# A change to a kernel

A Trainium2 kernel in raw Bass for eight cores. Each change is traced through the code before it is run; then its result is given, and at the end why.

## The inputs

From the reference program:

~~~python
kernel_name = 'mk_sandwich_d1_jaxref_1024_b5df21'
~~~

The reference program's inputs, by name, type and shape, before any split over the cores:

~~~text
L0_attn_x: float32 [4, 4096, 1024]
L0_attn_w_qkv: float32 [3072, 1024]
L0_attn_b_qkv: float32 [3072]
L0_attn_w_out: float32 [1024, 1024]
L0_attn_b_out: float32 [1024]
L0_attn_omega: float32 [2, 16, 64, 32]
L0_attn_quad_nodes: float32 [2]
L0_attn_quad_weights: float32 [2]
L0_ffn_rail_maker: float32 [4, 64, 16, 16]
L0_ffn_rail_up_proj: float32 [4, 64, 64, 16]
L0_ffn_w_cproj: float32 [1024, 16384]
~~~

## The kernel

This version passes the check below. Parts that the changes do not touch are left out, as marked.

~~~python
import numpy as np
from collections import Counter
from contextlib import ExitStack
import concourse.bass as bass
import concourse.mybir as mybir
from concourse.bass_utils import run_bass_kernel_spmd
F32 = mybir.dt.float32
BF16 = mybir.dt.bfloat16
AF = mybir.ActivationFunctionType
ALU = mybir.AluOpType
AP = bass.AP
B, T, DM = 4, 4096, 1024
NOWN = 2048
DB = 8
EPS = 1e-5
E20 = float(np.exp(np.float32(20.0)))
EM20 = float(np.exp(np.float32(-20.0)))
INV_SQRT32 = float(np.float32(1.0) / np.float32(np.sqrt(np.float32(32.0))))
NSCALE = float(2.0 ** 20)
LN_NS_HALF = float(10.0 * np.log(2.0))
NB, NC = 16, 8
NT = 16
NG = 16
STR = ([(g, tb) for tb in range(4) for g in range(2)]
       + [(g, tb) for g in range(2, NG - 2) for tb in range(4)]
       + [(g, tb) for tb in range(4) for g in range(NG - 2, NG)])
NSTR = len(STR)
LAST = NSTR - 1
NA = 6
SEMS = (
    "din", "deye", "dcst", "dcs2", "dwk0", "dwk1", "dwv0", "dwv1", "dwq", "dwo", "drt", "dbf", "dlo",
    "dxl0", "dxl1", "dxa0", "dxa1", "dao0", "dao1", "dai0", "dai1", "dxt0", "dxt1", "dx10", "dx11", "dl3",
    "dwc00", "dwc01", "dwc10", "dwc11", "dlt", "dxr0", "dxr1", "dxr2", "dxr3", "dout",
    "v_sv", "a_sv", "v_ini", "a_hi", "v_lo", "v_cst", "v_st1", "a_rs1", "v_lnx", "p_tx", "v_tx", "a_tx",
    "p_k", "a_zk", "a_sqk", "p_nk", "v_nk", "a_rnk", "p_mk", "v_znk", "a_fk", "v_fk",
    "p_tk", "v_tk", "p_q", "a_zq", "a_sqq", "p_nq", "v_nq", "a_rnq", "p_bq", "v_znq", "p_mq",
    "a_fq", "v_fq", "p_v", "a_v", "p_S", "a_S", "p_ks", "v_ks", "p_x", "v_A", "p_c", "v_ctx",
    "p_tc", "v_tc", "p_o", "a_o", "v_sh", "v_s2", "a_r2", "v_x1", "v_s3", "a_r3", "v_lt",
    "p_tl", "a_tl", "p_rb", "v_rb", "p_ra", "a_ge", "p_cp", "v_oa", "v_sf", "v_sm", "a_rf", "v_nmf",
    "a_ap", "v_fin",
)
HEADS = ((0, 6), (6, 12), (12, 16))
def p_order(b):
    if b < 0:
        return []
    if b == 0:
        return ([("TX", 0, 0), ("TX", 0, 1), ("K", 0, 0), ("K", 0, 1), ("TX", 1, 0), ("TX", 1, 1),
                 ("K", 1, 0), ("K", 1, 1), ("K", 0, 2), ("K", 0, 3), ("K", 1, 2), ("K", 1, 3)]
                + [("V", 0, 0), ("V", 0, 1), ("V", 1, 0), ("V", 1, 1), ("V", 0, 2), ("V", 0, 3)]
# ... lines 50 to 52 left out
    a, z = b - 1, b - 2
    own, inner, z_in = NC <= b < NB, a >= NC, z >= NC
    if b == NB - 1:
        return ([("K", b, 0), ("TK", a, 0), ("K", b, 1), ("TC", z, 1), ("TK", a, 1), ("K", b, 2),
# ... lines 57 to 109 left out
    if own:
        o += [("Q", b, 3)]
    if inner:
        o += [("C", a, 3), ("C", a, 4), ("O", a, 0), ("C", a, 5), ("O", a, 1)]
    return o
def f_order(b):
    a = b - 1
    own, inner = NC <= b < NB, a >= NC
    o = []
    if b == NB:
        return [("KS", a, 0)]
    if b == 0:
        return [u for h in range(2) for k in range(2)
                for u in (("NK", k, h), ("MK", k, 2 * h), ("MK", k, 2 * h + 1))]
    if b == 1:
        return [("KS", 0, 0)]
    if b == NC:
        return ([("NK", b, 0)] + [("MK", b, u) for u in range(4)] + [("KS", a, 0), ("NQ", b, 0),
                ("BQ", b, 0), ("BQ", b, 1), ("MQ", b, 0), ("MQ", b, 1)])
    if a > NC:
        o += [("BQ", a, 0), ("BQ", a, 1), ("MQ", a, 0), ("MQ", a, 1)]
    if inner:
        o += [("BQ", a, 2), ("BQ", a, 3), ("MQ", a, 2), ("MQ", a, 3)]
    if b < NC:
        o += [("NK", b, 0), ("MK", b, 0), ("MK", b, 1), ("NK", b, 1)]
    elif own:
        o += [("NK", b, 0), ("MK", b, 0), ("MK", b, 1)]
    if b < NB:
        o += [("MK", b, 2), ("MK", b, 3)]
    if b == NB - 1:
        return o + [("NQ", b, 0), ("KS", a, 0), ("BQ", b, 0), ("BQ", b, 1), ("MQ", b, 0), ("MQ", b, 1),
                    ("BQ", b, 2), ("BQ", b, 3), ("MQ", b, 2), ("KS", a, 1), ("MQ", b, 3)]
    if own or a >= 0 and b < NC or inner:
        o += [("KS", a, 0)]
    if inner and own:
        o += [("KS", a, 1)]
    if own:
        o += [("NQ", b, 0)]
    return o
P_USE = [u for b in range(-1, NB + 1) for u in p_order(b)]
F_USE = [u for b in range(NB + 1) for u in f_order(b)]
P_BANK = {u: i % 3 for i, u in enumerate(P_USE)}
F_BANK = {u: i % 2 for i, u in enumerate(F_USE)}
def v_count(b, j):
    if b < 2:
        return 4 * (j // 2) + 2 * b + j % 2 + 1
    return 4 * b + j + 1
def nk_count(b, h):
    return fk_count(b, h) if b < NC else NC + b + 1
def fk_count(b, h):
    return 2 * h + b + 1 if b < 2 else 2 * b + h + 1
def k_count(b, i):
    return 4 * (i // 2) + 2 * b + i % 2 + 1 if b < 2 else 4 * b + i + 1
def build_nc():
    nc = bass.Bass("TRN2", target_bir_lowering=False)
    def dram_in(name, shape):
        return nc.dram_tensor(name, list(shape), F32, kind="ExternalInput")
# ... lines 167 to 184 left out
    y_out = nc.dram_tensor("y_out", [NOWN, DM], F32, kind="ExternalOutput")
    x1_dr = nc.dram_tensor("x1_dr", [NOWN, DM], F32)
    ao_dr = nc.dram_tensor("ao_dr", [NOWN, DM], F32)
    ln3_dr = nc.dram_tensor("ln3_dr", [4 * 128, DM], BF16)
    es = ExitStack()
    with es:
        def sb(n, shp, dt):
            return es.enter_context(nc.sbuf_tensor(n, list(shp), dt))
# ... lines 193 to 202 left out
        onec = sb("onec", (128, 1), BF16)
# ... lines 204 to 228 left out
        rmt_bf = es_rmt.enter_context(nc.sbuf_tensor("rmt_bf", [16, 4096], BF16))
        es_rmt.close()
        xt = [sb("xt0", (128, DM), F32), sb("xt1", (128, DM), F32)]
        ai = [sb("ai0", (128, DM), F32), sb("ai1", (128, DM), F32)]
        lnt = [sb("lnt0", (128, DM), BF16), sb("lnt1", (128, DM), BF16)]
        S = {s: es.enter_context(nc.semaphore("sem_" + s)) for s in SEMS}
        with nc.psum_tensor("psS", [128, 512], F32) as psS, \
             nc.psum_tensor("psX", [128, 1024], F32) as psX, \
             nc.psum_tensor("psF0", [128, 512], F32) as psF0, \
             nc.psum_tensor("psF1", [128, 512], F32) as psF1, \
             nc.psum_tensor("psP0", [128, 512], F32) as psP0, \
             nc.psum_tensor("psP1", [128, 512], F32) as psP1, \
             nc.psum_tensor("psP2", [128, 512], F32) as psP2:
            psF, psP = [psF0, psF1], [psP0, psP1, psP2]
        with nc.psum_tensor("ps_below", [128, 5 * 512], F32), \
             nc.psum_tensor("psPt0", [128, 1024], BF16) as psPt0, \
             nc.psum_tensor("psPt1", [128, 1024], BF16) as psPt1, \
             nc.psum_tensor("psPt2", [128, 1024], BF16) as psPt2:
            psPt = [psPt0, psPt1, psPt2]
        psB = es.enter_context(nc.psum_tensor("psB", [128, 2048], F32))
        psZ = es.enter_context(nc.psum_tensor("psZ", [128, 2048], F32))
        es_attn = ExitStack()
        def sba(n, shp, dt):
            return es_attn.enter_context(nc.sbuf_tensor(n, list(shp), dt))
# ... lines 253 to 256 left out
        with nc.sbuf_tensor("qf_last", [128, 2048], BF16) as qf_last:
# ... lines 258 to 261 left out
        with nc.sbuf_tensor("ao2", [128, 512], F32) as ao2, \
             nc.sbuf_tensor("ao3", [128, 512], F32) as ao3:
# ... lines 264 to 268 left out
        kT = [sba("kT0", (128, 2048), BF16), sba("kT1", (128, 2048), BF16)]
# ... lines 270 to 274 left out
        def sbo(n, shp, dt):
            return es_own.enter_context(nc.sbuf_tensor(n, list(shp), dt))
# ... lines 277 to 289 left out
        def x_buf(b, tt):
            return xt[tt] if b == 1 else xl[tt]
        def q_feat(a):
            return qf if a < NB - 1 else qf_last
        def o_buf(a, j):
            return ao[j] if a == NB - 1 else ao[j % 2]
        es_own.close()
        with nc.sbuf_tensor("rut_bf", [16, 16384], BF16) as rut_bf:
            pass
        with nc.sbuf_tensor("bvo_f", [1, 2 * DM], F32) as bvo_f, \
             nc.sbuf_tensor("bvo_lo", [1, 2 * DM], BF16) as bvo_lo:
            pass
        es_attn.close()
        wc0 = sb("wc0", (128, 8 * 1024), BF16)
        l3 = [sb("l3_%d" % i, (128, 4 * 1024), BF16) for i in range(2)]
        wcb = [wc0, sb("wc1", (128, 8 * 1024), BF16)]
        l3 += [sb("l3_%d" % i, (128, 4 * 1024), BF16) for i in range(2, 4)]
        hb = [sb("h%d" % i, (128, 8 * 512), BF16) for i in range(3)]
        oacc = sb("oacc", (128, 16 * 1024), F32)
        x1t = [xt[0], ai[0], xt[1], ai[1]]
        def tensor_program(t):
            n = Counter()
            heldP, heldF = {}, {}
            def p_bank(use, freed, count):
                assert P_USE[n["P"]] == use
                n["P"] += 1
                k = P_BANK[use]
                if k in heldP:
                    t.wait_ge(S[heldP[k][0]], heldP[k][1])
                heldP[k] = (freed, count)
                return k
            def f_bank(use, freed, count):
                assert F_USE[n["F"]] == use
                n["F"] += 1
                k = F_BANK[use]
                if k in heldF:
                    t.wait_ge(S[heldF[k][0]], heldF[k][1])
                heldF[k] = (freed, count)
                return psF[k]
            def turn(bank, src):
                for db in range(DB):
                    m = t.transpose(psPt[bank][:, db * 128:(db + 1) * 128],
                                    src[:, db * 128:(db + 1) * 128], eye_bf[:, :])
                return m
            def tx(b, tt):
                freed = ("v_tx", 2 * b + tt + 1) if b <= NC + 1 else ("a_tx", 2 * (b - NC - 2) + tt + 1)
                k = p_bank(("TX", b, tt), *freed)
                t.wait_ge(S["v_lnx"], 2 * b + tt + 1)
                turn(k, lnx[tt]).then_inc(S["p_tx"], 1)
            def tk(a, c):
                k = p_bank(("TK", a, c), "v_tk", 2 * (a - NC) + c + 1)
                t.wait_ge(S["v_fk"], fk_count(a, 1))
                turn(k, kT[a % 2][:, c * 1024:c * 1024 + 1024]).then_inc(S["p_tk"], 1)
            def tc(a, c):
                k = p_bank(("TC", a, c), "v_tc", 2 * (a - NC) + c + 1)
                t.wait_ge(S["v_ctx"], 6 * (a - NC) + 3 * c + 3)
                turn(k, ctx[c]).then_inc(S["p_tc"], 1)
            def tl(k):
                bank = p_bank(("TL", 0, k), "a_tl", k + 1)
                t.wait_ge(S["v_lt"], k + 1)
                turn(bank, lnt[k % 2]).then_inc(S["p_tl"], 1)
            def proj(k, w, b, i, jj):
                for db in range(DB):
                    c = db * 1024 + (2 * i + jj) * 128
                    m = t.matmul(psP[k][:, jj * 256:(jj + 1) * 256], w[:, c:c + 128],
                                 AP(xT[b % 2], db * 128, [[2048, 128], [1024, 2], [1, 128]]),
                                 start=(db == 0), stop=(db == DB - 1))
                return m
# ... lines 358 to 372 left out
            def proj_q(b, i, jj):
                if jj == 0:
                    p_bank(("Q", b, i), "a_zq", 4 * (b - NC) + i + 1)
                    if b == NC and i == 0:
                        t.wait_ge(S["dwq"], 16)
                m = proj(P_BANK["Q", b, i], wq_bf, b, i, jj)
                if jj:
                    m.then_inc(S["p_q"], 1)
            def proj_v(b, j, part):
                oh, tt = j // 2, j % 2
                if part == 0:
                    p_bank(("V", b, j), "a_v", v_count(b, j))
                    if b == 0 and tt == 0:
                        t.wait_ge(S["dwv%d" % oh], 16)
                    if b == 0 and j == 0:
                        t.wait_ge(S["a_hi"], 1)
                        t.wait_ge(S["dlo"], 16)
                ps = psP[P_BANK["V", b, j]]
                for db in range(4 * part, 4 * part + 4):
                    t.matmul(ps[:, :], xT[b % 2][:, tt * 1024 + db * 128:tt * 1024 + db * 128 + 128],
                             wv_bf[:, db * 1024 + oh * 512:db * 1024 + oh * 512 + 512],
                             start=(db == 0), stop=False)
                if part:
                    t.matmul(ps[:, :], ones[:, :], biasrows[:, oh * 512:oh * 512 + 512],
                             start=False, stop=True).then_inc(S["p_v"], 1)
            def norm_k(b, h, halves):
                ps = f_bank(("NK", b, h), "v_nk", nk_count(b, h))
                t.wait_ge(S["a_sqk"], fk_count(b, halves[-1]))
                for hf in halves:
                    for tt in range(2):
                        for q in range(4):
                            sc, c = (4 * hf + q) * 256 + tt * 128, 16 * hf + 8 * tt + 2 * q
                            m = t.matmul(ps[:, c:c + 2], sq[:, sc:sc + 128], sel2_bf[:, :],
                                         start=True, stop=True)
                m.then_inc(S["p_nk"], 1)
            def om_k(b, u):
                h, tt = u // 2, u % 2
                ps = f_bank(("MK", b, u), "v_znk", k_count(b, u))
                t.wait_ge(S["a_zk"], k_count(b, 2 * h + 1))
                for q in range(4):
                    jb = 4 * h + q
                    m = t.matmul(ps[:, q * 128:(q + 1) * 128],
                                 zK[:, jb * 256 + tt * 128:jb * 256 + tt * 128 + 128],
                                 omega_bf[:, jb * 128:(jb + 1) * 128], start=True, stop=True)
                m.then_inc(S["p_mk"], 1)
            def norm_q(b):
                ps = f_bank(("NQ", b, 0), "v_nq", b - NC + 1)
                t.wait_ge(S["a_sqq"], 2 * (b - NC) + 2)
                for jb in range(8):
                    g = jb % 4
                    m = t.matmul(ps[32 * g:32 * g + 32, 0:256], selN_bf[:, jb * 32:jb * 32 + 32],
                                 sq[:, jb * 256:(jb + 1) * 256], start=(jb < 4), stop=(jb >= 4),
                                 tile_position=(0, 32 * g), skip_group_check=True)
                m.then_inc(S["p_nq"], 1)
            def spread(ps, rn, i):
                for jj in range(2):
                    jb = 2 * i + jj
                    m = t.matmul(ps[:, jj * 256:(jj + 1) * 256], selT_bf[:, jb * 128:(jb + 1) * 128],
                                 rn[:, :], start=True, stop=True)
                return m
            def spread_q(a, i):
                ps = f_bank(("BQ", a, i), "v_znq", 4 * (a - NC) + i + 1)
                t.wait_ge(S["a_rnq"], a - NC + 1)
                spread(ps, rnQ, i).then_inc(S["p_bq"], 1)
            def om(ps, zn, i):
                for jj in range(2):
                    jb = 2 * i + jj
                    c = (i % 2) * 512 + jj * 256
                    m = t.matmul(ps[:, jj * 256:(jj + 1) * 256], omega_bf[:, jb * 128:(jb + 1) * 128],
                                 zn[:, c:c + 256], start=True, stop=True)
                return m
            def om_q(a, i):
                ps = f_bank(("MQ", a, i), "a_fq", 4 * (a - NC) + i + 1)
                t.wait_ge(S["v_znq"], 4 * (a - NC) + i + 1)
                om(ps, znQ, i).then_inc(S["p_mq"], 1)
            def state(a, c):
                t.wait_ge(S["v_fk"], fk_count(a, 1))
                t.wait_ge(S["a_v"], v_count(a, 3))
                if a >= NC:
                    t.wait_ge(S["a_S"], 1 + 2 * (a - NC) + c)
                for p in range(8):
                    for hh in range(2):
                        kw = {} if hh == 0 else {"tile_position": (0, 64)}
                        kc = c * 1024 + p * 128 + hh * 64
                        vc = c * 1056 + (2 * p + hh) * 66
                        m = t.matmul(psS[hh * 64:hh * 64 + 64, p * 64:p * 64 + 64],
                                     kT[a % 2][:, kc:kc + 64], va[a % 2][:, vc:vc + 64],
                                     start=(a == 0 and c == 0 and p == 0), stop=True,
                                     skip_group_check=True, **kw)
                m.then_inc(S["p_S"], 1)
            def key_sums(a, c, chunks):
                n["ks"] += 1
                ps = f_bank(("KS", a, c), "v_ks", n["ks"])
                t.wait_ge(S["v_fk"], fk_count(a, 1))
                for p in range(8):
                    for cc in chunks:
                        kc = cc * 1024 + p * 128
                        m = t.matmul(ps[:, p:p + 1], kT[a % 2][:, kc:kc + 128], onec[:, :],
                                     start=(cc == chunks[0]), stop=(cc == chunks[-1]))
                m.then_inc(S["p_ks"], 1)
            def scores(a, c, h):
                k = 4 * (a - NC) + 2 * c + h
# ... lines 475 to 478 left out
                for pp in range(4):
                    s0 = (4 * h + pp) * 256 + c * 128
                    k0 = c * 1024 + (4 * h + pp) * 128
                    for hh in range(2):
                        kw = {} if hh == 0 else {"tile_position": (64, 0)}
                        m = t.matmul(psX[:, hh * 512 + pp * 128:hh * 512 + pp * 128 + 128],
                                     kf[hh * 64:hh * 64 + 64, k0:k0 + 128],
                                     q_feat(a)[hh * 64:hh * 64 + 64, s0:s0 + 128],
                                     start=True, stop=True, **kw)
                m.then_inc(S["p_x"], 1)
            def context(a, c, g):
                u = 6 * (a - NC) + 3 * c + g
                ps = psP[p_bank(("C", a, 3 * c + g), "v_ctx", u + 1)]
                t.wait_ge(S["v_A"], 4 * (a - NC) + 2 * c + (1 if g == 0 else 2))
                t.wait_ge(S["a_S"], 1 + 2 * (a - NC) + c)
                t.wait_ge(S["v_ks"], NC + 2 * (a - NC) + c)
                h0, h1 = HEADS[g]
                for p in range(h0 // 2, h1 // 2):
                    o = (2 * p - h0) * 65
                    t.matmul(ps[:, o:o + 130], q_feat(a)[:, p * 256 + c * 128:p * 256 + c * 128 + 128],
                             AP(S_sb, p * 132, [[1056, 128], [66, 2], [1, 65]]), start=True, stop=False)
                    for e in range(2):
                        ca = (p // 4) * 1024 + e * 512 + (p % 4) * 128
                        vc = c * 1056 + (2 * p + e) * 66
                        m = t.matmul(ps[:, o + 65 * e:o + 65 * e + 65], Am[:, ca:ca + 128],
                                     va[a % 2][:, vc:vc + 65], start=False, stop=(e == 1))
                m.then_inc(S["p_c"], 1)
# ... lines 506 to 579 left out
            proj_v(0, 3, 1)
            tx(2, 0)
            proj_v(1, 2, 0)
            proj_v(1, 2, 1)
            tx(2, 1)
            proj_v(1, 3, 0)
            proj_v(1, 3, 1)
            state(0, 0)
            state(0, 1)
            key_sums(0, 0, (0, 1))
            for b in range(2, NC):
                a = b - 1
                for i in range(3):
                    proj_k(b, i, 0)
                    proj_k(b, i, 1)
                proj_k(b, 3, 0)
                norm_k(b, 0, (0,))
                proj_k(b, 3, 1)
                proj_v(b, 0, 0)
# ... lines 599 to 607 left out
                tx(b + 1, 0)
                proj_v(b, 2, 1)
                om_k(b, 2)
                proj_v(b, 3, 0)
                om_k(b, 3)
                proj_v(b, 3, 1)
                tx(b + 1, 1)
                state(a, 0)
                state(a, 1)
                key_sums(a, 0, (0, 1))
            t.wait_ge(S["dcs2"], 16 * 4)
            b, a = NC, NC - 1
            for i in range(4):
                proj_k(b, i, 0)
                proj_k(b, i, 1)
            proj_q(b, 0, 0)
            proj_q(b, 0, 1)
            state(a, 0)
            proj_q(b, 1, 0)
# ... lines 627 to 629 left out
            proj_q(b, 2, 0)
            om_k(b, 1)
            state(a, 1)
            proj_q(b, 2, 1)
            om_k(b, 2)
            proj_q(b, 3, 0)
            proj_q(b, 3, 1)
            om_k(b, 3)
            proj_v(b, 0, 0)
            key_sums(a, 0, (0, 1))
            proj_v(b, 0, 1)
            norm_q(b)
            proj_v(b, 1, 0)
            proj_v(b, 1, 1)
            spread_q(b, 0)
            tx(b + 1, 0)
            proj_v(b, 2, 0)
            spread_q(b, 1)
            proj_v(b, 2, 1)
# ... lines 649 to 831 left out
            def rails_batch(k):
                st, b = k // 2, k % 2
                grp, tb = STR[st]
                c0 = grp * 8 + b * 4
                ps = psZ
                if k == 0:
                    ps = psB
                    t.wait_ge(S["dlt"], 16 * 4)
                    t.wait_ge(S["v_A"], 4 * NC)
                    t.wait_ge(S["a_S"], 1 + 2 * NC - 1)
                    t.wait_ge(S["v_ks"], NC + 2 * NC - 1)
                    t.wait_ge(S["a_fq"], 4 * NC)
                elif k == 1:
                    t.wait_ge(S["v_ctx"], 6 * NC)
                    t.wait_ge(S["v_tc"], 2 * NC)
                    t.wait_ge(S["a_o"], 4 * NC)
                else:
                    t.wait_ge(S["a_ge"], k)
                t.wait_ge(S["a_tl"], n["tl"])
                for rg in range(4):
# ... lines 852 to 858 left out
            def late_tl(k):
                t.wait_ge(S["a_ge"], n["ra"])
                t.wait_ge(S["v_lt"], k + 1)
                turn(0, lnt[k % 2]).then_inc(S["p_tl"], 1)
                n["tl"] = k + 1
            def c_proj(T, halves=(0, 1)):
# ... lines 865 to 904 left out
        def vector_program(v):
            def stats(dst, src, slot):
                v.bn_stats(st6[:, 12 * slot:12 * slot + 6], src[:, 0:512])
                v.bn_stats(st6[:, 12 * slot + 6:12 * slot + 12], src[:, 512:1024])
                v.drain()
                return v.bn_aggr(dst, st6[:, 12 * slot:12 * slot + 12])
            def ln1_stats(b, tt):
                if b == 1:
                    v.wait_ge(S["dxa%d" % tt], 16)
                else:
                    v.wait_ge(S["dxl%d" % tt], 16 * (b if b else 1))
                stats(mv1[:, 2 * tt:2 * tt + 2], x_buf(b, tt), tt).then_inc(S["v_st1"], 1)
            def ln1_apply(b, tt):
                v.wait_ge(S["a_rs1"], b + 1)
                if b:
                    v.wait_ge(S["p_tx"], 2 * (b - 1) + tt + 1)
                v.tensor_scalar(lnx[tt][:, :], x_buf(b, tt)[:, :], mv1[:, 2 * tt:2 * tt + 1],
                                rs1[:, 2 + tt:3 + tt], op0=ALU.subtract,
                                op1=ALU.mult).then_inc(S["v_lnx"], 1)
            def tx(b, tt):
                v.wait_ge(S["p_tx"], 2 * b + tt + 1)
                if b >= 2:
                    v.wait_ge(S["p_v"], v_count(b - 2, 3))
                v.tensor_copy(xT[b % 2][:, tt * 1024:tt * 1024 + 1024],
                              psPt[P_BANK["TX", b, tt]][:, :]).then_inc(S["v_tx"], 1)
            def tk(a, c):
                v.wait_ge(S["p_tk"], 2 * (a - NC) + c + 1)
                if a > NC:
                    v.wait_ge(S["p_x"], 4 * (a - NC))
                v.tensor_copy(kf[:, c * 1024:c * 1024 + 1024],
                              psPt[P_BANK["TK", a, c]][:, :]).then_inc(S["v_tk"], 1)
            def tc(a, c):
                v.wait_ge(S["p_tc"], 2 * (a - NC) + c + 1)
                if a > NC:
                    v.wait_ge(S["p_o"], 4 * (a - 1 - NC) + 2 * c + 2)
                v.tensor_copy(ctxT[c][:, :], psPt[P_BANK["TC", a, c]][:, :]).then_inc(S["v_tc"], 1)
            def norm_k(b, h, halves):
                c = slice(16 * halves[0], 16 * halves[-1] + 16)
                v.wait_ge(S["p_nk"], nk_count(b, h))
                v.tensor_scalar(nrmK[:, c], psF[F_BANK["NK", b, h]][:, c],
                                1e-24, NSCALE, op0=ALU.max, op1=ALU.mult).then_inc(S["v_nk"], 1)
            def norm_q(b):
                v.wait_ge(S["p_nq"], b - NC + 1)
                v.tensor_scalar(nrmQ[:, :], psF[F_BANK["NQ", b, 0]][:, 0:256], 1e-24, NSCALE,
                                op0=ALU.max, op1=ALU.mult).then_inc(S["v_nq"], 1)
            def zn_k(b, u):
                h, tt = u // 2, u % 2
                v.wait_ge(S["p_mk"], k_count(b, u))
                if tt == 0:
                    v.wait_ge(S["a_rnk"], nk_count(b, h))
                    if b or h:
                        v.wait_ge(S["a_fk"], fk_count(b, h) - 1)
                v.tensor_tensor(AP(pk, tt * 512, [[1024, 128], [64, 8], [1, 64]]),
                                AP(psF[F_BANK["MK", b, u]], 0, [[512, 128], [64, 8], [1, 64]]),
                                AP(rnK, 16 * h + 8 * tt, [[32, 128], [1, 8], [0, 64]]),
                                op=ALU.mult).then_inc(S["v_znk"], 1)
            def zn_q(a, i):
                u = 4 * (a - NC) + i
                v.wait_ge(S["p_bq"], u + 1)
                if u >= 2:
                    v.wait_ge(S["p_mq"], u - 1)
                v.tensor_tensor(znQ[:, (i % 2) * 512:(i % 2) * 512 + 512], zQ[:, i * 512:i * 512 + 512],
                                psF[F_BANK["BQ", a, i]][:, :], op=ALU.mult).then_inc(S["v_znq"], 1)
            def feat_k(b, h):
                v.wait_ge(S["a_fk"], fk_count(b, h))
                if h == 0 and b >= 2:
                    v.wait_ge(S["p_S"], 2 * (b - 1))
                    v.wait_ge(S["p_ks"], b - 1 if b - 2 < NC else NC + 2 * (b - 1 - NC))
                v.tensor_scalar(eK[:, :], eK[:, :], E20, EM20, op0=ALU.min, op1=ALU.max)
                v.drain()
                v.tensor_tensor(AP(kT[b % 2], h * 512, [[2048, 128], [1024, 2], [1, 512]]),
                                AP(sK, 0, [[1024, 128], [512, 2], [1, 512]]),
                                AP(eK, 0, [[1024, 128], [512, 2], [1, 512]]),
                                op=ALU.mult).then_inc(S["v_fk"], 1)
            def feat_q(a, i):
                v.wait_ge(S["a_fq"], 4 * (a - NC) + i + 1)
                if NC < a < NB - 1 and i == 0:
                    v.wait_ge(S["p_c"], 6 * (a - NC))
                e = eQ[:, (i % 2) * 512:(i % 2) * 512 + 512]
                s = sQ[:, (i % 2) * 512:(i % 2) * 512 + 512]
                v.tensor_scalar(e, e, E20, EM20, op0=ALU.min, op1=ALU.max)
                v.drain()
                v.tensor_tensor(q_feat(a)[:, i * 512:i * 512 + 512], s, e,
                                op=ALU.mult).then_inc(S["v_fq"], 1)
            def key_sums(a, c, k):
                v.wait_ge(S["p_ks"], k)
                v.tensor_tensor(kc_run[:, :], kc_run[:, :], psF[F_BANK["KS", a, c]][:, 0:8], op=ALU.add)
                v.drain()
                v.tensor_copy(AP(S_sb, 64, [[1056, 64], [132, 8]]), kc_run[0:64, :])
                v.tensor_copy(AP(S_sb, 64 * 1056 + 130, [[1056, 64], [132, 8]]),
                              kc_run[64:128, :]).then_inc(S["v_ks"], 1)
            def mask(a, c, h):
                k = 4 * (a - NC) + 2 * c + h
                v.wait_ge(S["p_x"], k + 1)
                if k >= 2:
                    v.wait_ge(S["p_c"], 6 * (a - NC) + 3 * (c - 1) + (2 if h == 0 else 3))
                v.tensor_tensor(AP(Am, h * 1024, [[2048, 128], [128, 8], [1, 128]]),
                                AP(psX, 0, [[1024, 128], [128, 8], [1, 128]]),
                                AP(tri_bf, 0, [[128, 128], [0, 8], [1, 128]]),
                                op=ALU.mult).then_inc(S["v_A"], 1)
            def context(a, c, g):
                u = 6 * (a - NC) + 3 * c + g
                h0, h1 = HEADS[g]
                nh = h1 - h0
                ps = psP[P_BANK["C", a, 3 * c + g]]
                v.wait_ge(S["p_c"], u + 1)
                if a > NC and g == 0:
                    v.wait_ge(S["p_tc"], 2 * (a - 1 - NC) + c + 1)
                v.tensor_scalar(dnm[:, 0:nh], AP(ps, 64, [[512, 128], [65, nh]]), 1e-6, None, op0=ALU.max)
                v.drain()
                v.reciprocal(dnm[:, 6:6 + nh], dnm[:, 0:nh])
                v.drain()
                v.tensor_tensor(AP(ctx[c], h0 * 64, [[DM, 128], [64, nh], [1, 64]]),
                                AP(ps, 0, [[512, 128], [65, nh], [1, 64]]),
                                AP(dnm, 6, [[12, 128], [1, nh], [0, 64]]),
                                op=ALU.mult).then_inc(S["v_ctx"], 1)
            def o_stats(a, j):
                hh, oh = 4 * (a - NC) + j, j % 2
                k = hh // 2
                v.wait_ge(S["a_o"], hh + 1)
                if oh == 0 and k:
                    v.drain()
                v.bn_stats(st2[:, 6 * oh:6 * oh + 6], o_buf(a, j)[:, :]).then_inc(S["v_sh"], 1)
                if oh:
                    v.drain()
                    v.bn_aggr(mv2[:, 2 * k:2 * k + 2], st2[:, 0:12]).then_inc(S["v_s2"], 1)
            def out_resid(k):
                r = k % 2
                v.wait_ge(S["a_r2"], k + 1)
                v.wait_ge(S["dai%d" % r], 16 * (k // 2 + 1))
                v.wait_ge(S["dxt%d" % r], 16 * (k // 2 + 1))
                v.scalar_tensor_tensor(xt[r][:, :], ai[r][:, :], rs2[:, NT + k:NT + k + 1], xt[r][:, :],
                                       op0=ALU.mult, op1=ALU.add).then_inc(S["v_x1"], 1)
                v.tensor_tensor(cm2[:, k:k + 1], mv2[:, 2 * k:2 * k + 1], rs2[:, NT + k:NT + k + 1],
                                op=ALU.mult)
            def out_stats(k):
                v.drain()
                stats(mv3[:, 2 * (k % 2):2 * (k % 2) + 2], xt[k % 2], k % 2).then_inc(S["v_s3"], 1)
            def out_norm(k):
                tt = k % 2
                v.wait_ge(S["a_r3"], k + 1)
                if k >= 2:
                    v.wait_ge(S["p_tl"], k - 1)
                v.tensor_scalar(lnt[tt][:, :], xt[k % 2][:, :], mv3[:, 2 * tt:2 * tt + 1],
                                rs3[:, 2 + tt:3 + tt], op0=ALU.subtract,
                                op1=ALU.mult).then_inc(S["v_lt"], 1)
            def rails_build(r):
                v.wait_ge(S["p_rb"], r + 1)
                v.tensor_tensor(AP(railsM, r * 1024, [[4096, 128], [128, 8], [1, 128]]),
                                AP(psX, 0, [[1024, 128], [128, 8], [1, 128]]),
                                AP(diagmask_bf, 0, [[128, 128], [0, 8], [1, 128]]),
                                op=ALU.mult).then_inc(S["v_rb"], 1)
            v.memset(small_f[:, 0:12], 1.0)
# ... lines 1058 to 1085 left out
            v.tensor_tensor(bvo_lo[:, :], bvo_f[:, :], biasrows[0:1, :],
                            op=ALU.subtract).then_inc(S["v_lo"], 1)
            v.wait_ge(S["a_sv"], 1)
            v.tensor_scalar(svecs[:, 6:9], small_f[:, 0:3], INV_SQRT32, None, op0=ALU.mult)
# ... lines 1090 to 1108 left out
            norm_k(1, 1, (1,))
            feat_k(0, 1)
            ln1_apply(2, 0)
            ln1_apply(2, 1)
            zn_k(1, 2)
            zn_k(1, 3)
            tx(2, 0)
            tx(2, 1)
            feat_k(1, 1)
            key_sums(0, 0, 1)
            for b in range(2, NC):
                a = b - 1
                ln1_stats(b + 1, 0)
                ln1_stats(b + 1, 1)
                norm_k(b, 0, (0,))
                zn_k(b, 0)
                zn_k(b, 1)
                ln1_apply(b + 1, 0)
                ln1_apply(b + 1, 1)
                if 2 <= b < 6:
                    rails_build(b - 2)
                norm_k(b, 1, (1,))
                tx(b + 1, 0)
                feat_k(b, 0)
                zn_k(b, 2)
                zn_k(b, 3)
                tx(b + 1, 1)
                key_sums(a, 0, b)
                feat_k(b, 1)
            b, a = NC, NC - 1
            ln1_stats(b + 1, 0)
            ln1_stats(b + 1, 1)
            norm_k(b, 0, (0, 1))
            zn_k(b, 0)
            zn_k(b, 1)
            ln1_apply(b + 1, 0)
            ln1_apply(b + 1, 1)
            feat_k(b, 0)
            zn_k(b, 2)
            zn_k(b, 3)
            key_sums(a, 0, NC)
            norm_q(b)
            zn_q(b, 0)
            tx(b + 1, 0)
            zn_q(b, 1)
            tx(b + 1, 1)
            feat_k(b, 1)
            for b in range(NC + 1, NB - 1):
                a, z = b - 1, b - 2
                z_in = z >= NC
                ks = NC + 2 * (a - NC)
                k = b - NC - 2
                tk(a, 0)
                if z_in:
                    zn_q(a, 0)
                    zn_q(a, 1)
                    tc(z, 1)
                tk(a, 1)
                if k >= 1:
                    out_norm(k - 1)
# ... lines 1169 to 1201 left out
                    out_stats(k)
                context(a, 1, 0)
                context(a, 1, 1)
                context(a, 1, 2)
                o_stats(a, 0)
                key_sums(a, 1, ks + 2)
                norm_q(b)
                o_stats(a, 1)
            b, a, z = NB - 1, NB - 2, NB - 3
            ks = NC + 2 * (a - NC)
            tk(a, 0)
            zn_q(a, 0)
            zn_q(a, 1)
            tc(z, 1)
            tk(a, 1)
            out_norm(4)
            feat_q(a, 0)
            zn_q(a, 2)
            feat_q(a, 1)
# ... lines 1221 to 1261 left out
            o_stats(z, 1)
            out_stats(5)
            mask(a, 0, 1)
            context(a, 0, 0)
            o_stats(z, 2)
            out_norm(5)
            mask(a, 1, 0)
            context(a, 0, 1)
            context(a, 0, 2)
            key_sums(a, 0, NC + 2 * (a - NC) + 1)
            mask(a, 1, 1)
            tc(a, 0)
            o_stats(z, 3)
            context(a, 1, 0)
            context(a, 1, 1)
            context(a, 1, 2)
            out_resid(6)
            tc(a, 1)
            o_stats(a, 0)
# ... lines 1281 to 1288 left out
            def add_x1(tile, h0, h1):
                r = tile % 4
                c = tile * 1024
                v.wait_ge(S["a_ap"], tile + 1 if tile < NT - 1 else tile + h0 // 512 + 1)
                v.wait_ge(S["dxr%d" % r], 16 * (tile // 4 + 1))
                v.tensor_tensor(oacc[:, c + h0:c + h1], oacc[:, c + h0:c + h1], x1t[r][:, h0:h1],
                                op=ALU.add).then_inc(S["v_fin"], 1)
            def last_stats(tile):
                r = tile % 4
                v.drain()
                stats(mvf[:, 2 * r:2 * r + 2], oacc[:, tile * 1024:(tile + 1) * 1024],
                      tile % 2).then_inc(S["v_sf"], 1)
            def last_bias4(tb):
                v.wait_ge(S["a_rf"], tb + 1)
                v.tensor_tensor(smf[:, 0:4], AP(mvf, 0, [[8, 128], [2, 4]]), rsf[:, 4:8], op=ALU.mult)
                v.drain()
                v.scalar_tensor_tensor(rsf[:, 8:12], smf[:, 0:4], -1.0, cm2[:, 4 * tb:4 * tb + 4],
                                       op0=ALU.mult, op1=ALU.subtract).then_inc(S["v_nmf"], 4)
            def last_bias(tile):
                r = tile % 4
                v.wait_ge(S["a_rf"], 3 + r + 1)
                v.scalar_tensor_tensor(rsf[:, 8 + r:9 + r], smf[:, 4 + r:5 + r], rsf[:, 4 + r:5 + r],
                                       cm2[:, tile:tile + 1], op0=ALU.mult,
                                       op1=ALU.subtract).then_inc(S["v_nmf"], 1)
            for T in range(NSTR * 4):
                grp, tb = STR[T // 4]
# ... lines 1315 to 1335 left out
                else:
                    v.tensor_tensor(acc, acc, part, op=ALU.add).then_inc(S["v_oa"], 1)
                if grp == NG - 1:
                    last_stats(tile)
# ... lines 1340 to 1361 left out
        def scalar_program(a_):
            a = a_
            def rstd(ready, count, var, tmp, out, done, eps=EPS):
                a.wait_ge(S[ready], count)
                a.activation(tmp, var, AF.Ln, bias=EPS)
                a.drain()
                a.activation(out, tmp, AF.Exp, scale=-0.5).then_inc(S[done], 1)
            def ln1_rstd(b):
                rstd("v_st1", 2 * b + 2, AP(mv1, 1, [[4, 128], [2, 2]]), rs1[:, 0:2], rs1[:, 2:4], "a_rs1")
            def evict(z, ps, i, col):
                for jj in range(2):
                    c = i * 512 + jj * 256
                    m = a.activation(z[:, c:c + 256], ps[:, jj * 256:jj * 256 + 256], AF.Identity,
                                     bias=bqkv_sb[:, col + 2 * i + jj:col + 1 + 2 * i + jj])
                return m
            def tx(b, tt):
                a.wait_ge(S["p_tx"], 2 * b + tt + 1)
                if b - 2 == NC:
                    a.wait_ge(S["p_v"], 4 * (b - 2) + 4)
                else:
                    a.wait_ge(S["p_q"], 4 * (b - 2 - NC) + 4)
                a.copy(xT[b % 2][:, tt * 1024:tt * 1024 + 1024],
                       psPt[P_BANK["TX", b, tt]][:, :]).then_inc(S["a_tx"], 1)
            def evict_k(b, i):
                a.wait_ge(S["p_k"], k_count(b, i))
                if b:
                    a.wait_ge(S["p_mk"], k_count(b - 1, 2 * (i // 2) + 1))
                evict(zK, psP[P_BANK["K", b, i]], i, 8).then_inc(S["a_zk"], 1)
            def evict_q(b, i):
                a.wait_ge(S["p_q"], 4 * (b - NC) + i + 1)
                if b > NC:
                    a.wait_ge(S["v_znq"], 4 * (b - NC - 1) + i + 1)
                evict(zQ, psP[P_BANK["Q", b, i]], i, 0).then_inc(S["a_zq"], 1)
            def square_k(b, j):
                a.drain()
                if b > NC:
                    a.wait_ge(S["p_nq"], b - NC)
                elif b:
                    a.wait_ge(S["p_nk"], nk_count(b - 1, j))
                a.activation(sq[:, j * 1024:j * 1024 + 1024], zK[:, j * 1024:j * 1024 + 1024],
                             AF.Square).then_inc(S["a_sqk"], 1)
            def square_q(b, j):
                a.drain()
                a.wait_ge(S["p_nk"], nk_count(b, 0))
                a.activation(sq[:, j * 1024:j * 1024 + 1024], zQ[:, j * 1024:j * 1024 + 1024],
                             AF.Square).then_inc(S["a_sqq"], 1)
            def inv_k(b, h, halves):
                c = slice(16 * halves[0], 16 * halves[-1] + 16)
                a.wait_ge(S["v_nk"], nk_count(b, h))
                a.activation(nrmK[:, c], nrmK[:, c], AF.Ln)
                a.drain()
                a.activation(rnK[:, c], nrmK[:, c], AF.Exp, scale=-0.5,
                             bias=cst_b[:, 2:3]).then_inc(S["a_rnk"], 1)
            def inv_q(b):
                a.wait_ge(S["v_nq"], b - NC + 1)
                a.activation(nrmQ[:, :], nrmQ[:, :], AF.Ln)
                a.drain()
                a.activation(rnQ[:, :], nrmQ[:, :], AF.Exp, scale=-0.5,
                             bias=cst_b[:, 2:3]).then_inc(S["a_rnq"], 1)
            def feat_k(b, h):
                a.wait_ge(S["v_znk"], k_count(b, 2 * h + 1))
                if b or h:
                    a.wait_ge(S["v_fk"], fk_count(b, h) - 1)
                w = 9 if b < NC else 6
                for r in range(2):
                    e, q, x = (AP(y, 32 * r, [[1024, 128], [64, 16], [1, 32]]) for y in (eK, sK, pk))
                    a.activation(e, x, AF.Exp, bias=svecs[:, 4 + r:5 + r], scale=svecs[:, 1 + r:2 + r])
                    m = a.activation(q, x, AF.Square, scale=svecs[:, w + 1 + r:w + 2 + r])
                m.then_inc(S["a_fk"], 1)
# ... lines 1431 to 1440 left out
            def evict_v(b, j):
                oh, tt = j // 2, j % 2
                a.wait_ge(S["p_v"], v_count(b, j))
                a.copy(AP(va[b % 2], tt * 1056 + oh * 528, [[2 * 1056, 128], [66, 8], [1, 64]]),
                       AP(psP[P_BANK["V", b, j]], 0, [[512, 128], [64, 8], [1, 64]])
                       ).then_inc(S["a_v"], 1)
            def state(count):
                a.wait_ge(S["p_S"], count)
                if count > 2 * NC:
                    a.wait_ge(S["p_c"], 3 * (count - 2 * NC))
                a.copy(AP(S_sb, 0, [[1056, 64], [132, 8], [1, 64]]),
                       AP(psS, 0, [[512, 64], [64, 8], [1, 64]]))
                a.copy(AP(S_sb, 64 * 1056 + 66, [[1056, 64], [132, 8], [1, 64]]),
                       AP(psS, 64 * 512, [[512, 64], [64, 8], [1, 64]])).then_inc(S["a_S"], 1)
            def evict_o(q, j):
                hh, oh = 4 * (q - NC) + j, j % 2
                a.wait_ge(S["p_o"], hh + 1)
                if hh >= 2 and hh < 4 * NC - 2:
                    a.wait_ge(S["v_sh"], hh - 1)
                    a.wait_ge(S["dao%d" % oh], 16 * (hh // 2))
                a.copy(o_buf(q, j)[:, :], psP[P_BANK["O", q, j]][:, :]).then_inc(S["a_o"], 1)
            def rstd2(k):
                rstd("v_s2", k + 1, mv2[:, 2 * k + 1:2 * k + 2], rs2[:, k:k + 1],
                     rs2[:, NT + k:NT + k + 1], "a_r2")
            def rstd3(k):
                tt = k % 2
                rstd("v_s3", k + 1, mv3[:, 2 * tt + 1:2 * tt + 2], rs3[:, tt:tt + 1],
                     rs3[:, 2 + tt:3 + tt], "a_r3")
            def rstd3_two(k):
                a.wait_ge(S["v_s3"], k + 2)
                a.activation(rs3[:, 0:2], AP(mv3, 1, [[4, 128], [2, 2]]), AF.Ln, bias=EPS)
                a.drain()
                a.activation(rs3[:, 2:4], rs3[:, 0:2], AF.Exp, scale=-0.5).then_inc(S["a_r3"], 2)
# ... lines 1474 to 1685 left out
            def last_rstd4(tb):
                a.wait_ge(S["v_sf"], 4 * tb + 4)
                a.activation(rsf[:, 0:4], AP(mvf, 1, [[8, 128], [2, 4]]), AF.Ln, bias=EPS)
                a.drain()
                a.activation(rsf[:, 4:8], rsf[:, 0:4], AF.Exp, scale=-0.5).then_inc(S["a_rf"], 1)
# ... lines 1691 to 1700 left out
            def last_apply(tile, h0, h1):
                r = tile % 4
                acc = oacc[:, tile * 1024 + h0:tile * 1024 + h1]
                a.wait_ge(S["v_nmf"], tile + 1)
                a.activation(acc, acc, AF.Identity, bias=rsf[:, 8 + r:9 + r],
                             scale=rsf[:, 4 + r:5 + r]).then_inc(S["a_ap"], 1)
            for T in range(NSTR * 4):
                if T % 2 and T // 2 + 2 < 2 * NSTR:
# ... lines 1709 to 1727 left out
        def tok(dr, k):
            return AP(dr, k * 128 * DM, [[DM, 128], [1, DM]])
        def sync_program(s):
# ... lines 1731 to 1734 left out
            def x_load(b, tt):
                s.wait_ge(S["v_lnx"], 2 * ((b - 1) if b > 2 else 0) + tt + 1)
                src = tok(x_carry, 2 * b + tt) if b < NC else tok(x_own, 2 * (b - NC) + tt)
                s.dma_start(xl[tt][:, :], src).then_inc(S["dxl%d" % tt], 16)
            def spill(a, j):
                hh, oh = 4 * (a - NC) + j, j % 2
                s.wait_ge(S["a_o"], hh + 1)
                s.dma_start(AP(ao_dr, (hh // 2) * 128 * DM + oh * 512, [[DM, 128], [1, 512]]),
                            o_buf(a, j)[:, :]).then_inc(S["dao%d" % oh], 16)
# ... lines 1744 to 1773 left out
            for k in range(NT):
                s.wait_ge(S["v_fin"], k + 1)
                if k == NT - 1:
                    s.dma_start(AP(y_out, k * 128 * DM, [[DM, 128], [1, 512]]),
                                oacc[:, k * 1024:k * 1024 + 512]).then_inc(S["dout"], 16)
                    s.wait_ge(S["v_fin"], k + 2)
                    s.dma_start(AP(y_out, k * 128 * DM + 512, [[DM, 128], [1, 512]]),
                                oacc[:, k * 1024 + 512:k * 1024 + 1024]).then_inc(S["dout"], 16)
# ... lines 1782 to 1786 left out
        def gpsimd_program(g):
            def wpart(w, col, db0, ndb):
                return (AP(w, db0 * 1024, [[DB * 1024, 128], [1024, ndb], [1, 1024]]),
                        AP(wqkvT, db0 * 128 * 3072 + col, [[3072, 128], [128 * 3072, ndb], [1, 1024]]))
# ... lines 1791 to 1813 left out
            def wc_load(grp):
                for h in range(2):
                    g.dma_start(AP(wcb[grp % 2], h * 4096, [[8 * 1024, 128], [1024, 4], [1, 1024]]),
                                AP(wcT, (2 * grp + h) * 512 * 1024,
                                   [[1024, 128], [128 * 1024, 4], [1, 1024]])
                                ).then_inc(S["dwc%d%d" % (grp % 2, h)], 16)
            def tile_in(k):
                r = k % 2
                if k >= 2:
                    g.wait_ge(S["v_x1"], k - 1)
                g.wait_ge(S["dao0"], 16 * (k + 1))
                g.wait_ge(S["dao1"], 16 * (k + 1))
                g.dma_start(ai[r][:, :], tok(ao_dr, k)).then_inc(S["dai%d" % r], 16)
                if k >= 2:
                    g.wait_ge(S["dx1%d" % r], 16 * (k // 2))
                    g.wait_ge(S["v_lt"], k - 1)
                g.dma_start(xt[r][:, :], tok(x_own, k)).then_inc(S["dxt%d" % r], 16)
            def tile_out(k):
                g.wait_ge(S["v_x1"], k + 1)
                g.dma_start(tok(x1_dr, k), xt[k % 2][:, :]).then_inc(S["dx1%d" % (k % 2)], 16)
            def turned_out(k):
                g.wait_ge(S["a_tl"], k + 1)
                g.dma_start(tok(ln3_dr, k), stg[:, :]).then_inc(S["dl3"], 16)
            g.wait_ge(S["v_rb"], 4)
            tile_in(0)
            tile_in(1)
            for k in range(NA):
                tile_out(k)
                if k == 5:
                    g.wait_ge(S["p_q"], 4 * NC)
                    wc_load(1)
                tile_in(k + 2)
                if k < 4:
# ... lines 1847 to 1866 left out
_NC_CACHE = {}
def _get_nc():
    if "nc" not in _NC_CACHE:
        _NC_CACHE["nc"] = build_nc()
    return _NC_CACHE["nc"]
# ... lines 1872 to 1948 left out
~~~

## The check

Each version is built for the chip and then run in the instruction-level simulator with its race detector on. The run must end, and the outputs must be finite and agree with the reference within bounds. A version can fail by a data race, a semaphore race, a deadlock, NaN or inf, wrong values, a read of memory that it has not written, or a refusal by the build. The simulator fills memory that was never written with NaN and refuses most reads of bytes that still belong to an earlier tile.

## Change 1, to the kernel above

~~~diff
--- before.py
+++ after.py
@@ -37,7 +37,7 @@
     "a_fq", "v_fq", "p_v", "a_v", "p_S", "a_S", "p_ks", "v_ks", "p_x", "v_A", "p_c", "v_ctx",
     "p_tc", "v_tc", "p_o", "a_o", "v_sh", "v_s2", "a_r2", "v_x1", "v_s3", "a_r3", "v_lt",
     "p_tl", "a_tl", "p_rb", "v_rb", "p_ra", "a_ge", "p_cp", "v_oa", "v_sf", "v_sm", "a_rf", "v_nmf",
-    "a_ap", "v_fin",
+    "a_ap", "v_fin", "g_ks",
 )
 HEADS = ((0, 6), (6, 12), (12, 16))
 def p_order(b):
@@ -122,7 +122,7 @@
         return [u for h in range(2) for k in range(2)
                 for u in (("NK", k, h), ("MK", k, 2 * h), ("MK", k, 2 * h + 1))]
     if b == 1:
-        return [("KS", 0, 0)]
+        return []
     if b == NC:
         return ([("NK", b, 0)] + [("MK", b, u) for u in range(4)] + [("KS", a, 0), ("NQ", b, 0),
                 ("BQ", b, 0), ("BQ", b, 1), ("MQ", b, 0), ("MQ", b, 1)])
@@ -139,7 +139,7 @@
     if b == NB - 1:
         return o + [("NQ", b, 0), ("KS", a, 0), ("BQ", b, 0), ("BQ", b, 1), ("MQ", b, 0), ("MQ", b, 1),
                     ("BQ", b, 2), ("BQ", b, 3), ("MQ", b, 2), ("KS", a, 1), ("MQ", b, 3)]
-    if own or a >= 0 and b < NC or inner:
+    if inner:
         o += [("KS", a, 0)]
     if inner and own:
         o += [("KS", a, 1)]
@@ -307,6 +307,7 @@
         hb = [sb("h%d" % i, (128, 8 * 512), BF16) for i in range(3)]
         oacc = sb("oacc", (128, 16 * 1024), F32)
         x1t = [xt[0], ai[0], xt[1], ai[1]]
+        ksum = ai[0]
         def tensor_program(t):
             n = Counter()
             heldP, heldF = {}, {}
@@ -460,6 +461,15 @@
                                      start=(a == 0 and c == 0 and p == 0), stop=True,
                                      skip_group_check=True, **kw)
                 m.then_inc(S["p_S"], 1)
+            def carry_sums():
+                n["ks"] += 1
+                ps = f_bank(("KS", NC - 1, 0), "v_ks", 1)
+                t.wait_ge(S["g_ks"], NC + 1)
+                for p in range(8):
+                    for hl in range(2):
+                        m = t.matmul(ps[:, p:p + 1], lnt[hl][:, p * 128:p * 128 + 128], onec[:, :],
+                                     start=(hl == 0), stop=(hl == 1))
+                m.then_inc(S["p_ks"], 1)
             def key_sums(a, c, chunks):
                 n["ks"] += 1
                 ps = f_bank(("KS", a, c), "v_ks", n["ks"])
@@ -491,7 +501,7 @@
                 ps = psP[p_bank(("C", a, 3 * c + g), "v_ctx", u + 1)]
                 t.wait_ge(S["v_A"], 4 * (a - NC) + 2 * c + (1 if g == 0 else 2))
                 t.wait_ge(S["a_S"], 1 + 2 * (a - NC) + c)
-                t.wait_ge(S["v_ks"], NC + 2 * (a - NC) + c)
+                t.wait_ge(S["v_ks"], 1 + 2 * (a - NC) + c)
                 h0, h1 = HEADS[g]
                 for p in range(h0 // 2, h1 // 2):
                     o = (2 * p - h0) * 65
@@ -586,7 +596,6 @@
             proj_v(1, 3, 1)
             state(0, 0)
             state(0, 1)
-            key_sums(0, 0, (0, 1))
             for b in range(2, NC):
                 a = b - 1
                 for i in range(3):
@@ -614,7 +623,6 @@
                 tx(b + 1, 1)
                 state(a, 0)
                 state(a, 1)
-                key_sums(a, 0, (0, 1))
             t.wait_ge(S["dcs2"], 16 * 4)
             b, a = NC, NC - 1
             for i in range(4):
@@ -636,7 +644,7 @@
             proj_q(b, 3, 1)
             om_k(b, 3)
             proj_v(b, 0, 0)
-            key_sums(a, 0, (0, 1))
+            carry_sums()
             proj_v(b, 0, 1)
             norm_q(b)
             proj_v(b, 1, 0)
@@ -839,7 +847,7 @@
                     t.wait_ge(S["dlt"], 16 * 4)
                     t.wait_ge(S["v_A"], 4 * NC)
                     t.wait_ge(S["a_S"], 1 + 2 * NC - 1)
-                    t.wait_ge(S["v_ks"], NC + 2 * NC - 1)
+                    t.wait_ge(S["v_ks"], 1 + 2 * NC - 1)
                     t.wait_ge(S["a_fq"], 4 * NC)
                 elif k == 1:
                     t.wait_ge(S["v_ctx"], 6 * NC)
@@ -969,7 +977,10 @@
                 v.wait_ge(S["a_fk"], fk_count(b, h))
                 if h == 0 and b >= 2:
                     v.wait_ge(S["p_S"], 2 * (b - 1))
-                    v.wait_ge(S["p_ks"], b - 1 if b - 2 < NC else NC + 2 * (b - 1 - NC))
+                    if b - 2 < NC:
+                        v.wait_ge(S["g_ks"], b - 1)
+                    else:
+                        v.wait_ge(S["p_ks"], 1 + 2 * (b - 1 - NC))
                 v.tensor_scalar(eK[:, :], eK[:, :], E20, EM20, op0=ALU.min, op1=ALU.max)
                 v.drain()
                 v.tensor_tensor(AP(kT[b % 2], h * 512, [[2048, 128], [1024, 2], [1, 512]]),
@@ -1045,6 +1056,8 @@
                 v.wait_ge(S["a_r3"], k + 1)
                 if k >= 2:
                     v.wait_ge(S["p_tl"], k - 1)
+                else:
+                    v.wait_ge(S["p_ks"], 1)
                 v.tensor_scalar(lnt[tt][:, :], xt[k % 2][:, :], mv3[:, 2 * tt:2 * tt + 1],
                                 rs3[:, 2 + tt:3 + tt], op0=ALU.subtract,
                                 op1=ALU.mult).then_inc(S["v_lt"], 1)
@@ -1115,7 +1128,6 @@
             tx(2, 0)
             tx(2, 1)
             feat_k(1, 1)
-            key_sums(0, 0, 1)
             for b in range(2, NC):
                 a = b - 1
                 ln1_stats(b + 1, 0)
@@ -1133,7 +1145,6 @@
                 zn_k(b, 2)
                 zn_k(b, 3)
                 tx(b + 1, 1)
-                key_sums(a, 0, b)
                 feat_k(b, 1)
             b, a = NC, NC - 1
             ln1_stats(b + 1, 0)
@@ -1146,7 +1157,7 @@
             feat_k(b, 0)
             zn_k(b, 2)
             zn_k(b, 3)
-            key_sums(a, 0, NC)
+            key_sums(a, 0, 1)
             norm_q(b)
             zn_q(b, 0)
             tx(b + 1, 0)
@@ -1156,7 +1167,7 @@
             for b in range(NC + 1, NB - 1):
                 a, z = b - 1, b - 2
                 z_in = z >= NC
-                ks = NC + 2 * (a - NC)
+                ks = 1 + 2 * (a - NC)
                 k = b - NC - 2
                 tk(a, 0)
                 if z_in:
@@ -1208,7 +1219,7 @@
                 norm_q(b)
                 o_stats(a, 1)
             b, a, z = NB - 1, NB - 2, NB - 3
-            ks = NC + 2 * (a - NC)
+            ks = 1 + 2 * (a - NC)
             tk(a, 0)
             zn_q(a, 0)
             zn_q(a, 1)
@@ -1268,7 +1279,7 @@
             mask(a, 1, 0)
             context(a, 0, 1)
             context(a, 0, 2)
-            key_sums(a, 0, NC + 2 * (a - NC) + 1)
+            key_sums(a, 0, 1 + 2 * (a - NC) + 1)
             mask(a, 1, 1)
             tc(a, 0)
             o_stats(z, 3)
@@ -1834,6 +1845,21 @@
             def turned_out(k):
                 g.wait_ge(S["a_tl"], k + 1)
                 g.dma_start(tok(ln3_dr, k), stg[:, :]).then_inc(S["dl3"], 16)
+            for b in range(NC):
+                g.wait_ge(S["v_fk"], fk_count(b, 1))
+                for c in range(2):
+                    if b == 0 and c == 0:
+                        g.tensor_copy(ksum[:, :], kT[0][:, 0:1024])
+                        continue
+                    g.drain()
+                    m = g.tensor_tensor(ksum[:, :], ksum[:, :],
+                                        kT[b % 2][:, c * 1024:c * 1024 + 1024], op=ALU.add)
+                m.then_inc(S["g_ks"], 1)
+            g.drain()
+            g.tensor_copy(lnt[0][:, :], ksum[:, :])
+            g.drain()
+            g.tensor_tensor(lnt[1][:, :], ksum[:, :], lnt[0][:, :],
+                            op=ALU.subtract).then_inc(S["g_ks"], 1)
             g.wait_ge(S["v_rb"], 4)
             tile_in(0)
             tile_in(1)
~~~

### Trace

**1. The diff, in order.**
- SEMS gains `g_ks`.
- `f_order(1)` returns `[]`. The generic branch appends `("KS", a, 0)` only `if inner`, which alters F_USE and the F_BANK parity.
- `ksum = ai[0]` is a new name for a [128,1024] F32 buffer.
- PE: new `carry_sums` reads `lnt[0]`, `lnt[1]` and `onec`. The `key_sums` calls of blocks 0 to 7 go. `context` and `rails_batch` rebase `v_ks` from NC to 1.
- DVE: `feat_k` waits on `g_ks` or a rebased `p_ks`. `out_norm` gains `p_ks >= 1`. Eight carry `key_sums` become one, and the `ks` bases change.
- GpSimd: a new loop adds kT into `ksum`, then splits it into `lnt[0]` and `lnt[1]`, ahead of `g.wait_ge(S["v_rb"], 4)`.

**2. F-bank order.** For b = 2..7, `f_order` now holds only NK and MK uses, and PE calls no `key_sums` there. Block 8 lists NK, MK0..3, `("KS", 7, 0)`, NQ. PE runs `om_k(b, 3)`, then `carry_sums()` with `f_bank(("KS", NC - 1, 0), "v_ks", 1)`, then `norm_q(b)`, so the assert on F_USE agrees. For b = 9..14 `inner` is true, so both KS uses remain. b = 15 returns earlier and b = 16 returns at the top. Both engines take the bank from the same dictionary. The changed parity is therefore shared, and each reuse waits for the previous holder's semaphore.

**3. v_ks and p_ks counts.** `carry_sums` makes `n["ks"]` 1 and increments `p_ks` to 1. DVE meets it with `key_sums(a, 0, 1)` at b = 8, and `v_ks` becomes 1. Block 8 chunk 0 is count 2 and chunk 1 is count 3. `context(8, 0, g)` asks `v_ks >= 1`, the carry alone; `context(8, 1, g)` asks 2; `context(15, 1, g)` asks 16. The total is 1 + 16 = 17, and rails asks 1 + 16 - 1 = 16, as the last context does. DVE's printed `key_sums(a, 1, ks + 2)` gives 3 for a = 8. The chunk-0 calls among the omitted lines use an unseen expression.

**4. Is kT overwritten before GpSimd has read it?** `feat_k(2, 0)` waits `g_ks >= 1`, which follows block 0. `feat_k(5, 0)` waits 4, which covers block 3. `feat_k(9, 0)` waits 8, which covers block 7. `feat_k(10, 0)` waits `p_ks >= 3`: the carry plus block 8's two sums. The increment sits on the c = 1 add, and `g.drain()` before it finishes the c = 0 read. `p_S >= 2 * (b - 1)` still covers PE's state reads. All reuse of kT is ordered.

**5. Can the new waits form a cycle?** GpSimd at block b needs `v_fk >= fk_count(b, 1)`: 3 for block 0, 4 for block 1, 6 for block 2, 16 for block 7. DVE needs `g_ks >= b - 1` only two blocks later. PE's `carry_sums` at block 8 needs `g_ks >= 9`, which follows block 7's features; `feat_k(7, 1)` precedes all of DVE's block-8 work. `v_rb` reaches 4 at DVE's b = 5 regardless of GpSimd's position. GpSimd lines 1791 to 1813 are left out, so their waits are unseen. No printed edge closes a loop.

**6. GpSimd arithmetic.** The first access to `ksum` is `g.tensor_copy(ksum[:, :], kT[0][:, 0:1024])`, so no unwritten bytes are read. Every later add follows a drain. The Trainium skill's GPSIMD page says consecutive Pool instructions are no barrier between cores; here each op reads the partitions it writes, and a drain stands between as well. All operands are SBUF, so the PSUM ban is not touched. The last subtract reads `lnt[0]` after a drain and raises `g_ks` to 9. High plus low bf16 parts keep about 16 bits.

**7. carry_sums values.** kT holds tokens on partitions and features along the free dimension, so adding 16 chunks and contracting with `onec` gives the eight blocks' total. For each column p, the `hl == 0` matmul starts and `hl == 1` adds. Starting the next column clears has_written bits, but column p is already closed. The Trainium skill's PSUM page says only bits, not data, are cleared, so finished columns survive.

**8. Later use of lnt and ai[0].** `out_norm(0)` and `out_norm(1)` now wait `p_ks >= 1`, after PE read both halves. `tile_in(0)` writes `ai[0]` after `dao0 >= 16`. That descends from `a_o`, PE's context, `v_ks >= 1`, `p_ks` 1 and `g_ks` 9, the increment of the last `ksum` read. DMA issue order alone would not have ordered it; this chain does.

**9. Removed DVE drains.** The deleted `key_sums` calls held drains. Was any needed by a neighbour? `stats` drains before `bn_aggr`, `feat_k` drains between its two ops, and `ln1_apply` waits `a_rs1`, which descends from `v_st1`. The first remaining `kc_run` update comes long after initialisation, with drains in between, and it drains before copying.

**10. Are `ai[0]` and `lnt` free from block 0?** They are allocated after `es_rmt.close()`, and `g.wait_ge(S["v_rb"], 4)` stands before `tile_in(0)`, which writes both `ai[0]` and `xt[0]`. `ksum` is written before that wait. `rmt_bf` is [16, 4096] bf16, 8192 bytes per partition. If it is alone in `es_rmt`, it lies under `xt0` and `xt1`, 4096 bytes each, and `ai[0]` begins past it. If something precedes it in that stack, it reaches `ai[0]`, and the early write would race with its use. Lines 204 to 228 are left out, so its start is not shown.

**11. The lnt half of that question.** The `lnt` writes come after `v_fk` reaches 16. DVE issues that after `rails_build(3)`, which waited on `p_rb`, so PE's rails reads are over. Only `ksum` remains exposed to the unseen layout.

**12. Weighing.** Counts, bank order, kT reuse and the handover of `lnt` close on printed lines. The riskiest new access is the first `ksum` write into `ai[0]` ahead of the `v_rb` wait. The only printed member of `es_rmt`, 8192 bytes, is exactly used up by `xt0` and `xt1`, which leaves `ai[0]` clear. A hidden predecessor in that stack would make this a data race, the main doubt. The forecast is a pass with moderate confidence.

Verdict before the run: it passes the check (chance of passing: 60 in 100).

### Result

The version passed the check. It also gave the right result on a Trainium2 chip.

## Why change 1 passed

A near version deadlocked:

~~~text
DeadlockException: Deadlock detected!
simulate(): machine quiescent with 5 timeline(s) still parked — deadlock:
  Core 0: DVE is stuck at I-13511 (EventSemaphore, just before kernel.py:1002): sem_p_ks (Sem175) is 16 and must be >= 23. Everything found on this core that adds to it has run; PE I-6104 (Matmult, kernel.py:480) is the last in program order.
  Core 0: SP is stuck at I-16588 (EventSemaphore, just before kernel.py:1753): sem_a_o (Sem184) is 28 and must be >= 29. ACT I-15820 (TensorCopy, kernel.py:1472) would add 1, but comes 7 instructions after I-15813, where ACT is stuck; 3 more instructions would add to it.
[cut]
~~~

From that version to this one:

~~~diff
--- before.py
+++ after.py
@@ -1280,5 +1280,5 @@
             context(a, 0, 1)
             context(a, 0, 2)
-            key_sums(a, 0, NC + 2 * (a - NC) + 1)
+            key_sums(a, 0, 1 + 2 * (a - NC) + 1)
             mask(a, 1, 1)
             tc(a, 0)
~~~

The easiest place to break was a count left on the old base. After the change PE adds to `p_ks` once in `carry_sums`, twice for each of blocks 8 to 14, and once for block 15, since `f_order(NB)` returns only `[("KS", a, 0)]`: 1 + 14 + 1 = 16. The last DVE call, `key_sums(a, 0, 1 + 2 * (a - NC) + 1)`, gives 16 for a = 15, so its `v.wait_ge(S["p_ks"], k)` is met exactly.

The near version kept `NC + 2 * (a - NC) + 1`, which is 8 + 14 + 1 = 23, the old total with eight carry sums. Its message shows this: DVE holds with `sem_p_ks` at 16, needs 23, and every increment has run. The assignment of `a` is left out, but 23 fits only a = 15. DVE then never brings `v_ks` to 16, which `context(15, 1, g)` asks. SP waiting for `a_o` 29 at 28 is likely downstream, since the first output of block 15 never comes; the lines of the other three parked timelines are cut off.

The deciding rule comes from the code and the message: a `wait_ge` constant must not exceed the increments that are issued. The simulator pass settles nothing about the chip; the separate chip run gave the right result.

The trace in hindsight. The pass rested on steps 3 to 8, but the last `key_sums` count, where the near version hung, was never evaluated. Step 3 is false: "The total is 1 + 16 = 17". Block 15 has one KS use, so the total is 1 + 14 + 1 = 16, as the message shows. With 17 the margin looked like one; it is zero. Step 3 also left the chunk-0 calls open, though the last one is printed in the diff and gives 16. Step 12 named the `ksum` write as the riskiest access, on the left-out lines of step 10; the run reported no race there, which settles that doubt for the simulator. The deadlock doubt of step 5 about lines 1791 to 1813 is settled by the pass as well. Step 5 is also false where it says that `v_rb` reaches 4 "regardless of GpSimd's position": before `rails_build(3)` at b = 5, DVE runs `feat_k(2, 0)` to `feat_k(4, 0)`, which wait for `g_ks` 1 to 3. No cycle follows, because GpSimd waits for `v_rb` only after the loop that raises `g_ks`.

To carry over. When a change removes increments from a counting semaphore, recount the new total from the issue order and evaluate every remaining wait constant against it, the last call outside the loops included.
